# A change to a kernel

A Trainium2 kernel in Tile for eight cores. Each change is traced through the code before it is run; then its result is given, and at the end why.

## The inputs

From the reference program:

~~~python
kernel_name = 'mk_macaron_d1_jaxref_r4_37a46c'
_drawn_inputs = setup_float32
def setup_float32(seed: int=0):
    np.random.seed(seed)
    _w = jnp.asarray
    def _L0_attn_setup():
        import jax, jax.numpy as jnp
        import numpy as np
        H = 16
        def _split_heads(t):
            B, N, D = t.shape
            return t.reshape(B, N, H, D // H).transpose(0, 2, 1, 3)
        key = jax.random.key(0)
        ks = jax.random.split(key, 9)
        B, N, D = (4, 1024, 256)
        mk = lambda k, shape: jax.random.normal(k, shape, dtype=jnp.float32) * 0.02
        return {'x': jax.random.normal(ks[0], (B, N, D), dtype=jnp.float32), 'Wq': mk(ks[1], (D, D)), 'bq': mk(ks[2], (D,)), 'Wk': mk(ks[3], (D, D)), 'bk': mk(ks[4], (D,)), 'Wv': mk(ks[5], (D, D)), 'bv': mk(ks[6], (D,)), 'Wo': mk(ks[7], (D, D)), 'bo': mk(ks[8], (D,))}
    _L0_attn_in = _L0_attn_setup()
    def _L0_ffn_setup():
        import jax, jax.numpy as jnp
        import numpy as np
        E = 8
        K = 2
        CF = 1.25
        key = jax.random.key(0)
        kx, kr, kg, ku, kd = jax.random.split(key, 5)
        D, F = (256, 1024)
        x = jax.random.normal(kx, (4, 512, D), dtype=jnp.float32)
        router_w = 0.02 * jax.random.normal(kr, (E, D), dtype=jnp.float32)
        wg = jax.random.normal(kg, (E, D, F), dtype=jnp.float32) / np.sqrt(D)
        wu = jax.random.normal(ku, (E, D, F), dtype=jnp.float32) / np.sqrt(D)
        wd = jax.random.normal(kd, (E, F, D), dtype=jnp.float32) / np.sqrt(F)
        return {'x': x, 'router_w': router_w, 'wg': wg, 'wu': wu, 'wd': wd}
    _L0_ffn_in = _L0_ffn_setup()
    _d = {'L0_attn_x': _L0_attn_in['x'], 'L0_attn_Wq': _L0_attn_in['Wq'], 'L0_attn_bq': _L0_attn_in['bq'], 'L0_attn_Wk': _L0_attn_in['Wk'], 'L0_attn_bk': _L0_attn_in['bk'], 'L0_attn_Wv': _L0_attn_in['Wv'], 'L0_attn_bv': _L0_attn_in['bv'], 'L0_attn_Wo': _L0_attn_in['Wo'], 'L0_attn_bo': _L0_attn_in['bo'], 'L0_ffn_router_w': _L0_ffn_in['router_w'], 'L0_ffn_wg': _L0_ffn_in['wg'], 'L0_ffn_wu': _L0_ffn_in['wu'], 'L0_ffn_wd': _L0_ffn_in['wd']}
    _x0 = _d['L0_attn_x']
    _d['L0_attn_x'] = jax.random.normal(jax.random.fold_in(jax.random.key(0), 1), (4, 2048, 256), dtype=_x0.dtype)
    del _x0
    return _d
def setup_float32(seed=0):
    import zlib
    import numpy as np
    out = dict(_drawn_inputs(seed))
    spreads = {}
    factors = {'L0_attn_Wq': 26.057,
     'L0_attn_bq': 200.0,
     'L0_attn_Wv': 8.0,
     'L0_attn_bv': 5.917,
     'L0_attn_Wo': 6.276}
    for name, (base, spread) in spreads.items():
        noise = np.random.default_rng([zlib.crc32(name.encode()), seed]).standard_normal(out[name].shape)
        drawn = base * np.exp(spread * noise) if base else spread * noise
        out[name] = jnp.asarray(drawn.astype(out[name].dtype))
    for name, factor in factors.items():
        out[name] = (out[name] * factor).astype(out[name].dtype)
    return out
def setup_inputs():
    return {k: jnp.asarray(v).astype(jnp.bfloat16) for k, v in setup_float32(0).items()}
~~~

## The kernel

This version passes the check below.

~~~python
import math
import concourse.bass as bass
import concourse.tile as tile
from concourse import mybir
from concourse.libnrt import (
    TRN2_NUM_CORES_PER_NODE,
    PhysicalAddress,
    get_dma_mask_from_physical,
    logical_to_physical_core_id,
)
F32 = mybir.dt.float32
BF16 = mybir.dt.bfloat16
I32 = mybir.dt.int32
I16 = mybir.dt.int16
ALU = mybir.AluOpType
ACTF = mybir.ActivationFunctionType
AX = mybir.AxisListType
ET = mybir.EngineType
GROUPS = [list(range(8))]
S = 208
NP = 16
CAP = 1280.0
OOB = 4096
QS = (16 ** 0.5) ** (-0.25)
COARSE = 3
PASSES = 8
def input_shard_spec():
    return {"L0_attn_x": (("core_a", "core_b"), "hbm", None)}
def pipe(n, stages):
    for step in range(n + len(stages) - 1):
        for s in reversed(range(len(stages))):
            if 0 <= step - s < n:
                stages[s](step - s)
def kernel(tc, ins, outs):
    nc = tc.nc
    V, A, G, T = nc.vector, nc.scalar, nc.gpsimd, nc.tensor
    x_d = ins["L0_attn_x"]
    out = outs[0]
    pid = nc.partition_id()
    pools = []
    def pool(name, bufs, **kw):
        p = tc.tile_pool(name=name, bufs=bufs, **kw)
        pools.append(p)
        return p.__enter__()
    const = pool("const", 1)
    work = pool("work", 1)
    dram = pool("dram", 1, space=bass.MemoryType.DRAM)
    ps = pool("ps", 2, space=bass.MemoryType.PSUM)
    def psum(tag, shape, dt=F32, bufs=2):
        return ps.tile(shape, dt, name=tag, tag=tag, bufs=bufs)
    def wt(n, shape, dt=F32, bufs=1, tag=None):
        return work.tile(shape, dt, name=n, tag=tag or n, bufs=bufs)
    def table(name):
        tc.keep_in_program_order(A.preload_act_table_set(name))
    table("natural_log_exp_and_others")
    xb = const.tile([128, 8, 256], BF16, name="xb")
    xv = x_d.rearrange("a n d -> (a n) d").rearrange("(p t) d -> p t d", t=8)
    for c in range(2):
        nc.sync.dma_start(out=xb[:, 4 * c:4 * c + 4], in_=xv[:, 4 * c:4 * c + 4])
    rw = const.tile([8, 256], BF16, name="rw")
    nc.scalar.dma_start(out=rw[:], in_=ins["L0_ffn_router_w"][:, :])
    gate_d = dram.tile([8, 8], F32, name="gate_d")
    WG, WU, WD = [], [], []
    for e in range(8):
        WG.append(const.tile([128, 2, 1024], BF16, name=f"wg{e}"))
        WU.append(const.tile([128, 2, 1024], BF16, name=f"wu{e}"))
        WD.append(const.tile([128, 8, 256], BF16, name=f"wd{e}"))
    def load(e, which="gud"):
        for m in which:
            tile_ = {"g": WG, "u": WU, "d": WD}[m][e]
            nc.sync.dma_start(out=tile_[:], in_=ins["L0_ffn_w" + m][e].rearrange("(k p) n -> p k n", p=128))
    load(0)
    load(1, "gu")
    def iota(name, shape, pattern, base=0, cm=0, dt=F32):
        i = wt("iota_i", shape, I32, tag="k2", bufs=4)
        G.iota(i[:], pattern=pattern, base=base, channel_multiplier=cm)
        f = const.tile(shape, dt, name=name)
        G.tensor_copy(f[:], i[:])
        return f
    ident = const.tile([128, 128], BF16, name="ident")
    identf = const.tile([128, 128], F32, name="identf")
    rel = wt("rel", [128, 128], I32, tag="k1", bufs=7)
    with tc.high_priority():
        G.iota(rel[:], pattern=[[1, 128]], base=0, channel_multiplier=-1)
        V.tensor_scalar(ident[:], rel[:], 0.0, None, ALU.is_equal)
    V.tensor_scalar(identf[:], rel[:], 0.0, None, ALU.is_equal)
    tri = const.tile([128, 128], BF16, name="tri")
    V.tensor_scalar(tri[:], rel[:], 0.0, None, ALU.is_gt)
    ones = const.tile([128, 128], BF16, name="ones")
    V.memset(ones[:], 1.0)
    one = const.tile([128, 1], F32, name="one")
    V.memset(one[:], 1.0)
    eps = const.tile([128, 1], F32, name="eps")
    V.memset(eps[:], 1e-5)
    lnqs = const.tile([128, 1], F32, name="lnqs")
    V.memset(lnqs[:], math.log(QS))
    half = const.tile([128, 2, 128], BF16, name="half")
    V.memset(half[:], 0.0)
    V.memset(half[0:64, 0, :], 1.0)
    V.memset(half[64:128, 1, :], 1.0)
    rev = iota("rev", [128, 8, 8], [[0, 8], [-1, 8]], base=8)
    iota128 = iota("iota128", [128, 128], [[1, 128]], dt=BF16)
    iotaT = iota("iotaT", [128, 1, NP], [[0, 1], [1, NP]], base=1, dt=BF16)
    iotatok = const.tile([128, 8, 128], I16, name="iotatok")
    G.iota(iotatok[:], pattern=[[1, 8], [8, 128]], base=0, channel_multiplier=0)
    E256 = iota("E256", [128, 8, 8], [[256, 8], [0, 8]], base=128)
    vals = const.tile([128, 16, 3], BF16, name="vals")
    v_i = wt("v_i", [128, 3, 16], I32, tag="k1", bufs=7)
    G.iota(v_i[:, 0, :], pattern=[[0, 16]], base=0, channel_multiplier=8)
    G.iota(v_i[:, 1, :].rearrange("p (k t) -> p k t", k=2), pattern=[[0, 2], [1, 8]], base=0, channel_multiplier=0)
    G.iota(v_i[:, 2, :].rearrange("p (k t) -> p k t", k=2), pattern=[[1024, 2], [0, 8]], base=-OOB, channel_multiplier=0)
    G.tensor_copy(vals[:].rearrange("p j c -> p c j"), v_i[:])
    gridi = wt("gridi", [128, 4], I32)
    G.iota(gridi[:], pattern=[[1, 4]], base=1, channel_multiplier=0)
    g4 = wt("g4", [128, 4])
    V.tensor_copy(g4[:], gridi[:])
    V.tensor_scalar(g4[64:128], g4[64:128], 4.0, None, ALU.add)
    grids = const.tile([128, PASSES, 4], F32, name="grids")
    for r in range(PASSES):
        G.tensor_scalar(grids[:, r, :], g4[:], float(2.0 ** (-3 * (r + 1))), None, ALU.mult)
    hd = wt("hd", [128, 8, 16], I32, tag="k1", bufs=7)
    G.iota(hd[:], pattern=[[-16, 8], [0, 16]], base=0, channel_multiplier=1)
    bm1 = wt("bm1", [128, 8, 16], F32, tag="k1", bufs=7)
    bmask = const.tile([128, 8, 16], F32, name="bmask")
    bones = const.tile([128, 8, 16], BF16, name="bones")
    ew = [const.tile([128, 128], F32, name=f"ew{f}") for f in range(2)]
    thc = [const.tile([128, 8, 1], F32, name=f"thc{f}") for f in range(2)]
    thf = [const.tile([128, 8, 1], F32, name=f"thf{f}") for f in range(2)]
    every = const.tile([128, 8, 72], F32, name="every")
    rcv = [const.tile([128, 7, 512], BF16, name=f"rcv{c}") for c in range(4)]
    shared = [t[:] for t in (*ew, *thc, *thf, every, *rcv)]
    ccm = tc.collective(replica_groups=GROUPS, shared_outs=shared, sems=11)
    cc = ccm.__enter__()
    sems = list(cc.sems)
    rwT = const.tile([128, 2, 9], BF16, name="rwT")
    V.memset(rwT[:], 1.0 / 256)
    pr = psum("misc", [128, 2, 8], BF16)
    with tc.high_priority():
        for k in range(2):
            T.transpose(pr[:, k, :], rw[:, k * 128:(k + 1) * 128], ident[0:8, 0:8])
        V.tensor_copy(rwT[:, :, 0:8], pr[:])
    psr = psum("misc", [128, 8])
    for k in range(2):
        T.matmul(psr[:], lhsT=ones[:], rhs=rwT[:, k, 0:8], start=(k == 0), stop=(k == 1))
    sumrw = const.tile([128, 1, 8], F32, name="sumrw")
    V.tensor_copy(sumrw[:, 0, :], psr[:])
    x1 = const.tile([128, 8, 256], F32, name="x1")
    mv = const.tile([128, 8, 2], F32, name="mv")
    rstd = const.tile([128, 8, 1], F32, name="rstd")
    nb = const.tile([128, 8, 1], F32, name="nb")
    def tt(c):
        return slice(2 * c, 2 * c + 2)
    def moments(x, c):
        for t in (2 * c, 2 * c + 1):
            st = wt("st", [128, 6], bufs=2)
            V.bn_stats(st[:], x[:, t, :])
            V.bn_aggr(mv[:, t, :], st[:])
    def rsqrt(ts=slice(0, 8)):
        A.activation(rstd[:, ts, 0], mv[:, ts, 1], ACTF.Ln, bias=eps[:])
        A.activation(rstd[:, ts, 0], rstd[:, ts, 0], ACTF.Exp, scale=-0.5)
        V.scalar_tensor_tensor(nb[:, ts, 0], mv[:, ts, 0], -1.0, rstd[:, ts, 0], ALU.mult, ALU.mult)
    def stats(x, c):
        moments(x, c)
        rsqrt(tt(c))
    def normalize(x, xn, c, store=None):
        for t in (2 * c, 2 * c + 1):
            A.activation(xn[:, t, :], x[:, t, :], ACTF.Identity, bias=nb[:, t], scale=rstd[:, t])
        if store is not None:
            nc.scalar.dma_start(out=store[:].rearrange("(p t) d -> p t d", t=8)[:, tt(c)], in_=xn[:, tt(c)])
    class Ffn:
        pass
    def make(f):
        s = Ffn()
        s.f = f
        s.scat = []
        s.eo7 = []
        s.xn_d = dram.tile([1024, 256], BF16, name=f"xn_d{f}")
        s.w_d = dram.tile([1024, 1], F32, name=f"w_d{f}")
        s.y_d = dram.tile([2048, 256], BF16, name=f"y_d{f}")
        return s
    F = [make(0), make(1)]
    def router(s, lg, x, xn):
        f = s.f
        sm = lambda n, shape, dt=F32, tag=None: wt(n, shape, dt, tag=tag)
        z = sm("z", [128, 8, 8])
        l12 = sm("l12", [128, 2, 8, 1])
        oh = sm("oh", [128, 2, 8, 8])
        mi = sm("mi", [128, 2, 8, 1])
        o = sm("o", [128, 8, 8])
        lm = sm("lm", [128, 8, 8])
        with tc.high_priority():
            V.tensor_tensor(z[:], lg[:, :, 8:9].to_broadcast([128, 8, 8]), sumrw[:].to_broadcast([128, 8, 8]), ALU.mult)
            V.tensor_tensor(z[:], lg[:, :, 0:8], z[:], ALU.subtract)
            for k in range(2):
                cur = lm if k else z
                if k:
                    V.scalar_tensor_tensor(lm[:], oh[:, 0], -1e30, z[:], ALU.mult, ALU.add)
                V.tensor_reduce(l12[:, k, :, 0], cur[:], AX.X, ALU.max)
                V.tensor_tensor(o[:], cur[:], l12[:, k].to_broadcast([128, 8, 8]), ALU.is_ge)
                V.tensor_tensor(o[:], o[:], rev[:], ALU.mult)
                V.tensor_reduce(mi[:, k, :, 0], o[:], AX.X, ALU.max)
                V.tensor_tensor(oh[:, k], rev[:], mi[:, k].to_broadcast([128, 8, 8]), ALU.is_equal)
            e2 = sm("e2", [128, 8])
            V.tensor_tensor(e2[:], l12[:, 1, :, 0], l12[:, 0, :, 0], ALU.subtract)
            V.tensor_tensor(e2[:], e2[:], rstd[:, :, 0], ALU.mult)
            A.activation(e2[:], e2[:], ACTF.Exp)
            ex = sm("ex", [128, 8, 8])
            G.tensor_tensor(ex[:], z[:], l12[:, 0].to_broadcast([128, 8, 8]), ALU.subtract)
            G.tensor_tensor(ex[:], ex[:], rstd[:].to_broadcast([128, 8, 8]), ALU.mult)
            A.activation(ex[:], ex[:], ACTF.Exp)
            Z = sm("Z", [128, 8])
            V.tensor_reduce(Z[:], ex[:], AX.X, ALU.add)
            V.scalar_tensor_tensor(Z[:], Z[:], 1e-6, e2[:], ALU.mult, ALU.add)
            V.tensor_scalar(Z[:], Z[:], 1.0, None, ALU.add)
            wk = sm("wk", [128, 2, 8, 1])
            V.reciprocal(wk[:, 0, :, 0], Z[:])
            V.tensor_tensor(wk[:, 1, :, 0], wk[:, 0, :, 0], e2[:], ALU.mult)
        W2 = sm("W2", [128, 2, 8, 8], tag="s05")
        V.tensor_tensor(W2[:], oh[:], wk[:].to_broadcast([128, 2, 8, 8]), ALU.mult)
        W = sm("W", [128, 8, 8])
        V.tensor_tensor(W[:].rearrange("p e t -> p t e"), W2[:, 0], W2[:, 1], ALU.add)
        s.oh, s.wk = oh, wk
        tc.keep_in_program_order(A.preload_act_table(ACTF.Silu))
        pw = psum("misc", [64, 128])
        T.transpose(pw[:], W[:].rearrange("p e t -> p (e t)"), identf[:])
        mine = sm("mine", [64, 128], tag="s05")
        V.tensor_copy(mine[:], pw[:])
        inc = 0
        for h in range(2):
            inc += cc.remote_dma_broadcast_einops(ew[f][h * 64:h * 64 + 64], mine[:], remote_sem=sems[f],
                                                  rearrange="R (S t) c -> S (R t) c")
        cc.wait_inc(sems[f], inc, acquire=[ew[f][:]])
        for c in range(4):
            normalize(x, xn, c, s.xn_d)
        s.lo = sm("lo0", [128, 1])
        V.memset(s.lo[:], 1e-30)
        s.thr = wt("thr", [128, 4], bufs=2)
        V.tensor_copy(s.thr[:], grids[:, 0])
        for r in range(COARSE):
            search_a(s, r)
            search_b(s, r)
        inc = cc.remote_dma_broadcast_einops(thc[f][:], s.lo[:], remote_sem=sems[2 + f], repeat="R p f -> S p R f")
        cc.wait_inc(sems[2 + f], inc, acquire=[thc[f][:]])
        keep = sm("keep", [128, 8, 8], BF16)
        V.tensor_tensor(keep[:], W[:], thc[f][:].to_broadcast([128, 8, 8]), ALU.is_ge)
        pp = psum("misc", [128, 8, 8])
        T.matmul(pp[:], lhsT=tri[:], rhs=keep[:], start=True, stop=False)
        for j in range(1, 8):
            T.matmul(pp[:, :, j:8], lhsT=ones[:], rhs=keep[:, :, 0:8 - j], start=False, stop=(j == 7))
        sel = sm("sel", [128, 8, 8])
        V.scalar_tensor_tensor(sel[:], pp[:], float(S), keep[:], ALU.is_lt, ALU.mult)
        gs = sm("gs", [128, 8, 8])
        V.tensor_tensor(gs[:], pp[:], E256[:], ALU.add)
        V.tensor_tensor(gs[:], gs[:], sel[:], ALU.mult)
        gk = sm("gk", [128, 2, 8, 8], tag="s05")
        gi = sm("gi", [128, 16], I32)
        for k in range(2):
            V.tensor_tensor(gk[:, k], gs[:].rearrange("p e t -> p t e"), oh[:, k], ALU.mult)
        with nc.allow_low_precision(reason="integers below 2**24"):
            V.tensor_reduce(gi[:], gk[:].rearrange("p k t e -> p (k t) e"), AX.X, ALU.add)
        ti = sm("ti", [128, 16], I32)
        pi = sm("pi", [128, 16], I32)
        pf = sm("pf", [128, 16])
        V.tensor_scalar(pi[:], gi[:], 127, None, ALU.bitwise_and)
        V.tensor_scalar(ti[:], gi[:], 7, None, ALU.arith_shift_right)
        V.tensor_copy(pf[:], pi[:])
        oT = sm("oT", [128, 16, NP], BF16)
        V.tensor_tensor(oT[:], iotaT[:].to_broadcast([128, 16, NP]), ti[:].unsqueeze(2).to_broadcast([128, 16, NP]), ALU.is_equal)
        oP = wt("oP", [128, 16, 128], BF16)
        s.oP, s.oT = oP, oT
        lr = sm("lr", [128, 16, 3, NP], BF16)
        plist = psum("misc", [128, 3, NP])
        for h in range(2):
            js = slice(8 * h, 8 * h + 8)
            (G if h else V).tensor_tensor(lr[:, js], oT[:, js].unsqueeze(2).to_broadcast([128, 8, 3, NP]),
                                          vals[:, js].unsqueeze(3).to_broadcast([128, 8, 3, NP]), ALU.mult)
        npf = sm("npf", [128, 4])
        G.tensor_scalar(npf[:], pf[:, 12:16], -1.0, None, ALU.mult)
        for j in range(16):
            if j < 12:
                V.tensor_scalar(oP[:, j, :], iota128[:], pf[:, j:j + 1], None, ALU.is_equal)
            else:
                ab = wt("ab", [128, 128], BF16, tag="junk", bufs=2)
                A.activation(ab[:], iota128[:], ACTF.Abs, bias=npf[:, j - 12:j - 11])
                A.activation(oP[:, j, :], ab[:], ACTF.Relu, bias=one[:], scale=-1.0)
            T.matmul(plist[:], lhsT=oP[:, j, :], rhs=lr[:, j], start=(j == 0), stop=(j == 15))
        s.idi = sm("idi", [128, NP], I32)
        s.dsti = sm("dsti", [128, NP], I32)
        lst = sm("lst", [128, 3, NP])
        V.tensor_copy(lst[:], plist[:])
        V.tensor_tensor(s.idi[:], lst[:, 0, :], lst[:, 1, :], ALU.add)
        s.last = V.scalar_tensor_tensor(s.dsti[:], s.idi[:], float(OOB), lst[:, 2, :], ALU.add, ALU.add).ins
    def slot_weights(s):
        whl = wt("whl", [128, 2, 16], BF16)
        s.wh = wh = wt("wh", [128, 16])
        wkv = s.wk[:].rearrange("p k t o -> p (k t o)")
        V.tensor_scalar(wh[:], wkv, 0.5, None, ALU.mult)
        V.tensor_copy(whl[:, 0, :], wh[:])
        V.tensor_tensor(whl[:, 1, :], wh[:], whl[:, 0, :], ALU.subtract)
        lw = wt("lw", [128, 16, 2, NP], BF16, tag="lr")
        V.tensor_tensor(lw[:], s.oT[:].unsqueeze(2).to_broadcast([128, 16, 2, NP]),
                        whl[:].rearrange("p c j -> p j c").unsqueeze(3).to_broadcast([128, 16, 2, NP]), ALU.mult)
        pw2 = psum("misc", [128, 2, NP])
        for j in range(16):
            T.matmul(pw2[:], lhsT=s.oP[:, j, :], rhs=lw[:, j], start=(j == 0), stop=(j == 15))
        wl = wt("wl", [128, 2, NP])
        V.tensor_copy(wl[:], pw2[:])
        s.ws = wt("ws", [128, NP])
        V.tensor_tensor(s.ws[:], wl[:, 0, :], wl[:, 1, :], ALU.add)
    def search_a(s, r):
        cnt = wt("cnt", [128, 4], BF16, bufs=2)
        for j in range(4):
            junk = wt("junk", [128, 128], BF16, bufs=2)
            V.tensor_scalar(junk[:], ew[s.f][:], s.thr[:, j:j + 1], 0.0, ALU.is_ge, ALU.add, accum_out=cnt[:, j:j + 1])
        s.pc = psum("misc", [128, 8])
        for h in range(2):
            T.matmul(s.pc[:, 4 * h:4 * h + 4], lhsT=half[:, h, :], rhs=cnt[:], start=True, stop=True)
    def search_b(s, r):
        idx = wt("idx", [128, 1], bufs=2)
        junk2 = wt("junk2", [128, 8], bufs=2)
        if r + 1 < PASSES:
            base = wt("base", [128, 4], bufs=2)
            V.tensor_scalar(base[:], grids[:, r + 1], s.lo[:], None, ALU.add)
        V.tensor_scalar(junk2[:], s.pc[:], CAP, 0.0, ALU.is_ge, ALU.add, accum_out=idx[:])
        step = float(2.0 ** (-3 * (r + 1)))
        if r + 1 < PASSES:
            thr = wt("thr", [128, 4], bufs=2)
            V.scalar_tensor_tensor(thr[:], idx[:].to_broadcast([128, 4]), step, base[:], ALU.mult, ALU.add)
            s.thr = thr
        lo = wt(f"lo{r + 1}", [128, 1])
        V.scalar_tensor_tensor(lo[:], idx[:], step, s.lo[:], ALU.mult, ALU.add)
        s.lo = lo
    def send_theta(s):
        f = s.f
        inc = cc.remote_dma_broadcast_einops(thf[f][:], s.lo[:], remote_sem=sems[4 + f], repeat="R p f -> S p R f")
        cc.wait_inc(sems[4 + f], inc, acquire=[thf[f][:]])
    def flags(s):
        f = s.f
        tk = wt("tk", [128, 2, 8, 8], tag="s05")
        for k in range(2):
            V.tensor_tensor(tk[:, k], s.oh[:, k], thf[f][:].rearrange("p e o -> p o e").to_broadcast([128, 8, 8]), ALU.mult)
        th = wt("th", [128, 16])
        V.tensor_reduce(th[:], tk[:].rearrange("p k t e -> p (k t) e"), AX.X, ALU.add)
        s.kf = kf = wt("kf", [128, 16])
        V.tensor_tensor(kf[:], s.wk[:].rearrange("p k t o -> p (k t o)"), th[:], ALU.is_ge)
        w7 = wt("w7", [128, 2, 8])
        V.tensor_tensor(w7[:].rearrange("p k t -> p (k t)"), kf[:], s.wh[:], ALU.mult)
        V.tensor_tensor(w7[:], w7[:], s.oh[:, :, :, 7], ALU.mult)
        w7s = wt("w7s", [128, 8])
        V.tensor_tensor(w7s[:], w7[:, 0], w7[:, 1], ALU.add)
        nc.sync.dma_start(out=s.w_d[:].rearrange("(p t) o -> p (t o)", t=8), in_=w7s[:])
        s.w7 = wt("w7g", [128, 2])
        for i in range(2):
            n = 128 if i == 0 else S - 128
            G.indirect_dma_start(out=s.w7[0:n, i:i + 1], out_offset=None, in_=s.w_d[:],
                                 in_offset=bass.IndirectOffsetOnAxis(ap=s.idi[0:n, 14 + i:15 + i], axis=0))
        idv = wt("idv", [128, 2])
        V.tensor_scalar(idv[:], s.dsti[:, 14:16], float(OOB), 8192.0, ALU.is_ge, ALU.mult)
        V.tensor_tensor(idv[:], idv[:], s.idi[:, 14:16], ALU.add)
        s.oh7 = wt("oh7", [128, 2, 8, 128], BF16)
        for i in range(2):
            V.tensor_scalar(s.oh7[:, i], iotatok[:], idv[:, i:i + 1], None, ALU.is_equal)
    def diagonals(s):
        s.dg = wt("dg", [128, 2, 8, 128], BF16, tag="oP")
        for k in range(2):
            for t in range(8):
                V.tensor_scalar(s.dg[:, k, t, :], ident[:], s.kf[:, k * 8 + t:k * 8 + t + 1], None, ALU.mult)
    yt = {}
    def fetch(s, c):
        y = wt("yt", [128, 2, 2, 256], BF16, tag="k2", bufs=4)
        rd = (nc.sync if c % 2 == 0 else nc.scalar).dma_start(
            out=y[:], in_=s.y_d[:].rearrange("(k p t) d -> p k t d", k=2, t=8)[:, :, tt(c)])
        for name in s.scat:
            tc.add_manual_dep(rd.ins, name, mybir.DependencyInfo(mybir.DependencyClass.Sync, mybir.DependencyReason.DATA),
                              reason="reads the scattered rows")
        yt[c] = y
    def experts(s):
        xgTs = [None] * 8
        hs = [None] * 8
        grp = f"scat{s.f}"
        size = lambda i: 128 if i % 2 == 0 else S - 128
        def gather(e):
            s.xg = getattr(s, "xg", {})
            xg = wt("xg", [128, 2, 256], BF16, tag="k1", bufs=7)
            s.xg[e] = xg
            for i in (2 * e, 2 * e + 1):
                n = size(i)
                G.indirect_dma_start(out=xg[0:n, i % 2, :], out_offset=None, in_=s.xn_d[:],
                                     in_offset=bass.IndirectOffsetOnAxis(ap=s.idi[0:n, i:i + 1], axis=0))
        def trans(e):
            xgT = xgTs[e] = wt("xgT", [128, 2, S], BF16, bufs=3)
            for i in (2 * e, 2 * e + 1):
                n = size(i)
                p = psum("tr", [128, 2, 128], BF16)
                for k in range(2):
                    T.transpose(p[:, k, 0:n], s.xg[e][0:n, i % 2, k * 128:(k + 1) * 128], ident[0:n, 0:n])
                o = (i % 2) * 128
                A.copy(xgT[:, :, o:o + n], p[:, :, 0:n])
        def up(e):
            h = wt("h", [128, 8, S], BF16, bufs=2)
            hs[e] = h
            for fp in range(4):
                pg = psum("pg", [128, 2, S])
                pu = psum("pu", [128, 2, S])
                for (w, p) in ((WG[e], pg), (WU[e], pu)):
                    for f in range(2):
                        for k in range(2):
                            T.matmul(p[:, f, :], lhsT=w[:, k, (fp * 2 + f) * 128:(fp * 2 + f + 1) * 128],
                                     rhs=xgTs[e][:, k, :], start=(k == 0), stop=(k == 1))
                sg = wt("sg", [128, 2, S], BF16, bufs=2)
                A.activation(sg[:], pg[:], ACTF.Silu)
                V.tensor_tensor(h[:, fp * 2:fp * 2 + 2, :], sg[:], pu[:], ALU.mult)
        def down(e):
            for i in (2 * e, 2 * e + 1):
                n = size(i)
                o = (i % 2) * 128
                pe_ = psum("misc", [128, 256])
                for f in range(8):
                    T.matmul(pe_[0:n, :], lhsT=hs[e][:, f, o:o + n], rhs=WD[e][:, f, :], start=(f == 0), stop=(f == 7))
                eo = wt("eo", [128, 256], BF16, bufs=5)
                w = s.w7[0:n, i % 2:i % 2 + 1] if e == 7 else s.ws[0:n, i:i + 1]
                if i % 2 == 0:
                    V.tensor_scalar(eo[0:n, :], pe_[0:n, :], w, None, ALU.mult)
                else:
                    A.activation(eo[0:n, :], pe_[0:n, :], ACTF.Copy, scale=w)
                if e == 7:
                    s.eo7.append(eo)
                    continue
                w = G.indirect_dma_start(out=s.y_d[:], out_offset=bass.IndirectOffsetOnAxis(ap=s.dsti[0:n, i:i + 1], axis=0),
                                         in_=eo[0:n, :], in_offset=None, bounds_check=2047, oob_is_err=False)
                tc.declare_no_dep(w.ins, group=grp, reason="rows of different slots differ")
                tc.add_to_no_dep_group(grp, w.ins)
                s.scat.append(w.ins.name)
        gather(0)
        gather(1)
        if s.f == 0:
            gated(2, s.xg[1][0:1, 1, 0:2].bitcast(F32), later[0])
        gather(2)
        with tc.issue_after(s.last):
            slot_weights(s)
        trans(0)
        for e in range(8):
            if e < 7:
                trans(e + 1)
            if e + 3 < 8:
                gather(e + 3)
            up(e)
            if s.f == 0 and e < 4:
                gated(3 + e, hs[e][0:1, 0, 0:2].bitcast(F32), later[1 + e])
            if 0 < e < 7:
                down(e - 1)
            if e == 6:
                flags(s)
                down(6)
            r = COARSE + e
            if r < PASSES:
                search_a(s, r)
                search_b(s, r)
                if r == PASSES - 1:
                    send_theta(s)
        table("natural_log_exp_and_others")
        diagonals(s)
        for c in range(4):
            fetch(s, c)
        down(7)
    def combine(s, src, dst, c):
        p = psum("pu", [128, 2, 256])
        for j in range(2):
            for k in range(2):
                T.matmul(p[:, j, :], lhsT=s.dg[:, k, 2 * c + j, :], rhs=yt[c][:, k, j, :], start=(k == 0), stop=False)
            for i in range(2):
                n = 128 if i == 0 else S - 128
                T.matmul(p[:, j, :], lhsT=s.oh7[0:n, i, 2 * c + j, :], rhs=s.eo7[i][0:n, :], start=False, stop=(i == 1))
        V.tensor_tensor(dst[:, tt(c), :], p[:], src[:, tt(c), :], ALU.add)
    xn = wt("xn", [128, 8, 256], BF16)
    xT = wt("xT", [128, 2, 8, 128], BF16)
    pl = psum("misc", [128, 8, 9])
    def xt0(c):
        p = psum("tr", [128, 2, 2, 128], BF16)
        for k in range(2):
            for j in range(2):
                T.transpose(p[:, k, j, :], xb[:, 2 * c + j, k * 128:(k + 1) * 128], ident[:])
        A.copy(xT[:, :, tt(c), :], p[:])
    def lg0(c):
        for t in (2 * c, 2 * c + 1):
            for k in range(2):
                T.matmul(pl[:, t, :], lhsT=xT[:, k, t, :], rhs=rwT[:, k, :], start=(k == 0), stop=(k == 1))
    with tc.high_priority():
        pipe(4, [xt0, lg0])
    for c in range(4):
        moments(xb, c)
    rsqrt()
    router(F[0], pl, xb, xn)
    def gated(i, ap, fn):
        g = nc.sync.dma_start(out=gate_d[i:i + 1, 0:1], in_=ap)
        with tc.issue_after(g.ins):
            fn()
    wqv = {}
    bias = {}
    zero = const.tile([128, 256], BF16, name="zero")
    G.memset(zero[:], 0.0)
    def clear(s):
        nc.sync.dma_start(out=s.y_d[:].rearrange("(p z) d -> p z d", p=128),
                          in_=zero[:].unsqueeze(1).to_broadcast([128, 16, 256]))
    def loads_a():
        clear(F[0])
        load(1, "d")
    def loads_b():
        load(2)
        load(3, "gu")
    def loads_attn():
        for n in ("Wq", "Wv", "Wo"):
            wqv[n] = const.tile([128, 2, 256], BF16, name=n)
            nc.sync.dma_start(out=wqv[n][:], in_=ins["L0_attn_" + n].rearrange("(k p) n -> p k n", p=128))
        for n in ("bq", "bv", "bo"):
            bias[n] = const.tile([1, 1, 256], BF16, name=n)
            nc.sync.dma_start(out=bias[n][:, 0, :], in_=ins["L0_attn_" + n].rearrange("(a n) -> a n", a=1))
    later = [
        lambda: (load(3, "d"), load(4, "gu")),
        lambda: (load(4, "d"), load(5, "gu")),
        lambda: (load(5, "d"), load(6, "gu")),
        lambda: (load(6, "d"), load(7, "gu")),
        lambda: (load(7, "d"), loads_attn()),
    ]
    gated(0, ew[0][0:1, 0:1], loads_a)
    gated(1, thc[0][0:1, 0, :], loads_b)
    V.tensor_scalar(bm1[:], hd[:], 0.0, None, ALU.is_ge)
    V.scalar_tensor_tensor(bmask[:], hd[:], 16.0, bm1[:], ALU.is_lt, ALU.mult)
    V.tensor_copy(bones[:], bmask[:])
    lane = const.tile([128, 16], F32, name="lane")
    V.tensor_reduce(lane[:], identf[:].rearrange("p (h e) -> p e h", h=8), AX.X, ALU.add)
    experts(F[0])
    gated(7, yt[2][0:1, 0, 0, 0:2].bitcast(F32), lambda: clear(F[1]))
    v = [wt("v", [128, 4, 256], BF16, tag="h", bufs=2) for _ in range(2)]
    qT = wt("qT", [128, 2, 8, 128], BF16, tag="oP")
    eb, eT = {}, {}
    pk = wt("pk", [128, 2, 2, 18])
    def xtr(c):
        p = psum("tr", [128, 2, 2, 128], BF16)
        for k in range(2):
            for j in range(2):
                T.transpose(p[:, k, j, :], xn[:, 2 * c + j, k * 128:(k + 1) * 128], ident[:])
        A.copy(xT[:, :, tt(c), :], p[:])
    def proj(c):
        pq = psum("pg", [128, 2, 256])
        T.matmul(pq[:], lhsT=ones[0:1, :], rhs=bias["bq"][:].to_broadcast([1, 2, 256]), start=True, stop=False)
        for j in range(2):
            for k in range(2):
                T.matmul(pq[:, j, :], lhsT=xT[:, k, 2 * c + j, :], rhs=wqv["Wq"][:, k, :], start=False, stop=(j == 1 and k == 1))
        pv = psum("pu", [128, 2, 256])
        for j in range(2):
            for k in range(2):
                T.matmul(pv[:, j, :], lhsT=xT[:, k, 2 * c + j, :], rhs=wqv["Wv"][:, k, :], start=(k == 0), stop=(k == 1))
        pqh = pq[:].rearrange("p j (h d) -> p (j h) d", h=16)
        mx = wt("mx", [128, 32, 1], bufs=2)
        V.tensor_reduce(mx[:, :, 0], pqh, AX.X, ALU.max)
        q = wt("q", [128, 2, 256], tag="k2", bufs=4)
        V.tensor_tensor(q[:].rearrange("p j (h d) -> p (j h) d", h=16), pqh, mx[:].to_broadcast([128, 32, 16]), ALU.subtract)
        e = wt("eb", [128, 2, 256], BF16, tag="k1", bufs=7)
        A.activation(e[:], q[:], ACTF.Exp)
        eb[c] = e
        A.copy(v[c // 2][:, 2 * (c % 2):2 * (c % 2) + 2, :], pv[:])
    def norm(c):
        eh = eb[c][:].rearrange("p j (h d) -> p (j h) d", h=16)
        sm_ = wt("qsum", [128, 32, 1], bufs=2)
        V.tensor_reduce(sm_[:, :, 0], eh, AX.X, ALU.add)
        V.reciprocal(sm_[:, :, 0], sm_[:, :, 0])
        V.tensor_scalar(sm_[:, :, 0], sm_[:, :, 0], float(QS), None, ALU.mult)
        e = wt("eT", [128, 2, 256], BF16, tag="k1", bufs=7)
        G.tensor_tensor(e[:].rearrange("p j (h d) -> p (j h) d", h=16), eh, sm_[:].to_broadcast([128, 32, 16]), ALU.mult)
        eT[c] = e
    def qtr(c):
        p = psum("tr", [128, 2, 2, 128], BF16)
        for k in range(2):
            for j in range(2):
                T.transpose(p[:, k, j, :], eT[c][:, j, k * 128:(k + 1) * 128], ident[:])
        A.copy(qT[:, :, tt(c), :], p[:])
    nm, kT, kk = {}, {}, {}
    def odd(fn):
        return lambda c: fn(c // 2) if c % 2 else None
    def kmax(g):
        m = pk[:, g, :, 17]
        V.tensor_reduce(m, qT[:, :, 4 * g:4 * g + 4, :].rearrange("p k t n -> p k (t n)"), AX.X, ALU.max)
        nm[g] = wt("nm", [128, 2], bufs=2)
        V.tensor_scalar(nm[g][:], m, -1.0, None, ALU.mult)
    def kexp(g):
        kT[g] = wt("kT", [128, 2, 4, 128], BF16, tag="k2", bufs=4)
        for k in range(2):
            A.activation(kT[g][:, k], qT[:, k, 4 * g:4 * g + 4, :], ACTF.Exp, bias=nm[g][:, k:k + 1], accum_out=pk[:, g, k, 16:17])
    def ktr(g):
        p = psum("tr", [128, 2, 4, 128], BF16)
        for k in range(2):
            for j in range(4):
                T.transpose(p[:, k, j, :], kT[g][:, k, j, :], ident[:])
        kk[g] = wt("kk", [128, 2, 4, 128], BF16, tag="k2", bufs=4)
        A.copy(kk[g][:, 0], p[:, 0])
        V.tensor_copy(kk[g][:, 1], p[:, 1])
    def kctx(g):
        pc = psum("misc", [128, 2, 8, 16])
        for k in range(2):
            for j in range(4):
                T.matmul(pc[:, k], lhsT=kk[g][:, k, j, :], rhs=v[g][:, j, k * 128:(k + 1) * 128], start=(j == 0), stop=(j == 3))
        cm = wt("cm", [128, 2, 8, 16], tag="k1", bufs=7)
        V.tensor_tensor(cm[:], pc[:], bmask[:].unsqueeze(1).to_broadcast([128, 2, 8, 16]), ALU.mult)
        V.tensor_reduce(pk[:, g, :, 0:16], cm[:].rearrange("p k h e -> p k e h"), AX.X, ALU.add)
    l1s = wt("l1s", [128, 8, 9])
    bow = wt("bow", [128, 1, 9])
    lo_, xlT = {}, {}
    def xlo(c):
        xf = wt("xf", [128, 2, 256], tag="k2", bufs=4)
        lo_[c] = wt("xlo", [128, 2, 256], BF16, tag="k1", bufs=7)
        for j in range(2):
            t = 2 * c + j
            G.tensor_scalar(xf[:, j], x1[:, t, :], rstd[:, t], nb[:, t], ALU.mult, ALU.add)
        G.tensor_tensor(lo_[c][:], xf[:], xn[:, tt(c)], ALU.subtract)
    def xlt(c):
        p = psum("tr", [128, 2, 2, 128], BF16)
        for k in range(2):
            for j in range(2):
                T.transpose(p[:, k, j, :], lo_[c][:, j, k * 128:(k + 1) * 128], ident[:])
        xl = wt("xlT", [128, 2, 2, 128], BF16, tag="k1", bufs=7)
        A.copy(xl[:], p[:])
        pl2 = psum("misc", [128, 2, 8])
        for j in range(2):
            n = 0
            for k in range(2):
                for src in (xT[:, k, 2 * c + j, :], xl[:, k, j, :]):
                    T.matmul(pl2[:, j, :], lhsT=src, rhs=rwT[:, k, 0:8], start=(n == 0), stop=(n == 3))
                    n += 1
        A.copy(l1s[:, tt(c), 0:8], pl2[:])
    pipe(4, [lambda c: combine(F[0], xb, x1, c), lambda c: stats(x1, c), lambda c: normalize(x1, xn, c), xtr, xlo, proj, norm, xlt, qtr, odd(kmax), odd(kexp), odd(ktr), odd(kctx)])
    inc = cc.remote_dma_broadcast_einops(every[:], pk[:].rearrange("p g k c -> p (g k c)"), remote_sem=sems[6], repeat="R p f -> S p R f")
    cc.wait_inc(sems[6], inc, acquire=[every[:]])
    sd = wt("sd", [128, 8, 1])
    V.tensor_scalar(sd[:, :, 0], mv[:, :, 1], 1e-5, None, ALU.add)
    V.tensor_tensor(sd[:], sd[:], rstd[:], ALU.mult)
    V.tensor_tensor(l1s[:, :, 0:8], l1s[:, :, 0:8], sd[:].to_broadcast([128, 8, 8]), ALU.mult)
    lmn = wt("lgm", [128, 8, 8])
    V.tensor_tensor(lmn[:], mv[:, :, 0:1].to_broadcast([128, 8, 8]), sumrw[:].to_broadcast([128, 8, 8]), ALU.mult)
    V.tensor_tensor(l1s[:, :, 0:8], l1s[:, :, 0:8], lmn[:], ALU.add)
    V.tensor_copy(l1s[:, :, 8], mv[:, :, 0])
    bvc = wt("bvc", [128, 2, 16], BF16)
    pbv = psum("tr", [128, 2, 2], BF16)
    for k in range(2):
        T.transpose(pbv[:, k, 0:1], bias["bv"][:, 0, k * 128:(k + 1) * 128], ident[0:1, 0:1])
    for k in range(2):
        V.tensor_tensor(bvc[:, k, :], pbv[:, k, 0:1].to_broadcast([128, 16]), lane[:], ALU.mult)
    pbt = psum("misc", [128, 2, 16])
    T.matmul(pbt[:], lhsT=bones[:].rearrange("p h e -> p (h e)"), rhs=bvc[:], start=True, stop=True)
    bvT = wt("bvT", [128, 2, 16])
    V.tensor_scalar(bvT[:], pbt[:], float(QS), None, ALU.mult)
    pb = psum("pu", [128, 1, 256])
    T.matmul(pb[:], lhsT=ones[0:1, :], rhs=bias["bo"][:], start=True, stop=True)
    bob = wt("bob", [128, 1, 256], tag="k1", bufs=7)
    A.copy(bob[:], pb[:])
    for c in range(4):
        G.tensor_tensor(x1[:, tt(c), :], x1[:, tt(c), :], bob[:].to_broadcast([128, 2, 256]), ALU.add)
    pT = psum("tr", [128, 2, 2, 128], BF16)
    for k in range(2):
        for m in range(2):
            T.transpose(pT[:, m, k, :], wqv["Wo"][:, k, m * 128:(m + 1) * 128], ident[:])
    WoT = wt("WoT", [128, 2, 256], BF16, tag="k1", bufs=7)
    A.copy(WoT[:].rearrange("p m (k c) -> p m k c", k=2), pT[:])
    pR = psum("misc", [128, 2, 9])
    for k in range(2):
        for m in range(2):
            T.matmul(pR[:, k, :], lhsT=WoT[:, m, k * 128:(k + 1) * 128], rhs=rwT[:, m, :], start=(m == 0), stop=(m == 1))
    WoR = wt("WoR", [128, 2, 2, 9], BF16)
    V.tensor_copy(WoR[:, :, 0, :], pR[:])
    V.tensor_tensor(WoR[:, :, 1, :], pR[:], WoR[:, :, 0, :], ALU.subtract)
    bor = wt("bor", [128, 2, 1], BF16)
    pbo = psum("tr", [128, 2, 2], BF16)
    for k in range(2):
        T.transpose(pbo[:, k, 0:1], bias["bo"][:, 0, k * 128:(k + 1) * 128], ident[0:1, 0:1])
    V.tensor_copy(bor[:], pbo[:, :, 0:1])
    pbw = psum("misc", [128, 9])
    for k in range(2):
        T.matmul(pbw[:], lhsT=bor[:, k, :].to_broadcast([128, 128]), rhs=rwT[:, k, :], start=(k == 0), stop=(k == 1))
    V.tensor_copy(bow[:, 0, :], pbw[:])
    V.tensor_tensor(l1s[:], l1s[:], bow[:].to_broadcast([128, 8, 9]), ALU.add)
    pr2 = wt("pr2", [128, 4, 2, 18])
    V.tensor_copy(pr2[:].rearrange("p (r g) k c -> p r (g k c)", r=2), every[:, bass.ds((pid // 2) * 2, 2), :])
    mm = wt("mm", [128, 1, 2])
    V.tensor_reduce(mm[:, 0, :], pr2[:, :, :, 17].rearrange("p r k -> p k r"), AX.X, ALU.max)
    sc = wt("sc", [128, 4, 2, 1])
    V.tensor_tensor(sc[:, :, :, 0], pr2[:, :, :, 17], mm[:].to_broadcast([128, 4, 2]), ALU.subtract)
    A.activation(sc[:], sc[:], ACTF.Exp)
    V.tensor_tensor(pr2[:, :, :, 0:17], pr2[:, :, :, 0:17], sc[:].to_broadcast([128, 4, 2, 17]), ALU.mult)
    ct = wt("ct", [128, 2, 17])
    V.tensor_reduce(ct[:], pr2[:, :, :, 0:17].rearrange("p r k c -> p k c r"), AX.X, ALU.add)
    V.reciprocal(ct[:, :, 16], ct[:, :, 16])
    M = wt("M", [128, 2, 256], BF16)
    MR = wt("MR", [128, 2, 2, 9], BF16)
    cn = wt("cn", [128, 2, 16])
    V.tensor_tensor(cn[:], ct[:, :, 0:16], ct[:, :, 16:17].to_broadcast([128, 2, 16]), ALU.mult)
    V.scalar_tensor_tensor(cn[:], cn[:], float(QS), bvT[:], ALU.mult, ALU.add)
    bd = wt("bd", [128, 2, 8, 16], BF16)
    V.tensor_tensor(bd[:], bmask[:].unsqueeze(1).to_broadcast([128, 2, 8, 16]), cn[:].unsqueeze(2).to_broadcast([128, 2, 8, 16]), ALU.mult)
    pbd = psum("tr", [128, 2, 128], BF16)
    for k in range(2):
        T.transpose(pbd[:, k, :], bd[:, k].rearrange("p h e -> p (h e)"), ident[:])
    bT2 = wt("bT", [128, 2, 128], BF16)
    V.tensor_copy(bT2[:], pbd[:])
    for k in range(2):
        bT = bT2[:, k, :]
        pm = psum("misc", [128, 256])
        T.matmul(pm[:], lhsT=bT, rhs=wqv["Wo"][:, k, :], start=True, stop=True)
        A.copy(M[:, k, :], pm[:])
        pmr = psum("pu", [128, 2, 9])
        T.matmul(pmr[:, 0, :], lhsT=bT, rhs=WoR[:, k, 0, :], start=True, stop=False)
        T.matmul(pmr[:, 0, :], lhsT=bT, rhs=WoR[:, k, 1, :], start=False, stop=True)
        V.tensor_copy(MR[:, k, 0, :], pmr[:, 0, :])
        V.tensor_tensor(MR[:, k, 1, :], pmr[:, 0, :], MR[:, k, 0, :], ALU.subtract)
    pl3 = psum("misc", [128, 8, 2, 9])
    def rlog(t):
        for k in range(2):
            T.matmul(pl3[:, t], lhsT=qT[:, k, t, :], rhs=MR[:, k], start=(k == 0), stop=(k == 1))
    def outp(c):
        po = psum("pg", [128, 2, 256])
        for j in range(2):
            for k in range(2):
                T.matmul(po[:, j, :], lhsT=qT[:, k, 2 * c + j, :], rhs=M[:, k, :], start=(k == 0), stop=(k == 1))
        V.tensor_tensor(x1[:, tt(c), :], po[:], x1[:, tt(c), :], ALU.add)
    xn2 = wt("xn2", [128, 8, 256], BF16, tag="xn")
    lg2 = wt("lg2", [128, 8, 9])
    with tc.high_priority():
        for t in range(8):
            rlog(t)
        V.tensor_tensor(lg2[:], pl3[:, :, 0, :], l1s[:], ALU.add)
        V.tensor_tensor(lg2[:], pl3[:, :, 1, :], lg2[:], ALU.add)
    ss = wt("ss", [128, 4])
    m2 = wt("m2", [128, 4])
    for c in range(4):
        outp(c)
        if c < 2:
            moments(x1, c)
        else:
            for t in (2 * c, 2 * c + 1):
                sq = wt("sq", [128, 256], BF16, tag="k1", bufs=7)
                A.activation(sq[:], x1[:, t, :], ACTF.Square, accum_out=ss[:, t - 4:t - 3])
    V.tensor_copy(mv[:, 4:8, 0], lg2[:, 4:8, 8])
    V.tensor_tensor(m2[:], mv[:, 4:8, 0], mv[:, 4:8, 0], ALU.mult)
    V.scalar_tensor_tensor(mv[:, 4:8, 1], ss[:], 1.0 / 256, m2[:], ALU.mult, ALU.subtract)
    rsqrt()
    router(F[1], lg2, x1, xn2)
    experts(F[1])
    ob = wt("ob", [128, 8, 256], BF16, tag="xT")
    for c in range(4):
        combine(F[1], x1, ob, c)
    outv = out.rearrange("b n d -> (b n d)").rearrange("(r p t d) -> p r t d", r=8, p=128, t=8)
    for arm in tc.SwitchCoreId([ET.Pool, ET.SP, ET.Activation], n=TRN2_NUM_CORES_PER_NODE):
        rank = arm.logical % 8
        here = lambda r: logical_to_physical_core_id(arm.logical - rank + r, arm.node_id_4, trn_type="TRN2")
        mask = lambda r: get_dma_mask_from_physical(here(r), here(0))
        if rank:
            pa = PhysicalAddress.from_phys(here(0))
            for c in range(4):
                cc.remote_dma(rcv[c][:, rank - 1, :], ob[:, tt(c), :].rearrange("p t d -> p (t d)"), remote_sem=sems[7 + c],
                              pid=pa.pnc, routing_id=pa.rid, dma_engine_mask=mask(rank))
        else:
            total = sum(bin(mask(r)).count("1") for r in range(1, 8))
            for c in range(4):
                nc.sync.dma_start(out=outv[:, 0, tt(c), :], in_=ob[:, tt(c), :])
            for c in range(4):
                cc.wait_inc(sems[7 + c], total, acquire=[rcv[c][:]])
                nc.scalar.dma_start(out=outv[:, 1:8, tt(c), :], in_=rcv[c][:].rearrange("p r (t d) -> p r t d", t=2))
    ccm.__exit__(None, None, None)
    for p in reversed(pools):
        p.__exit__(None, None, None)
~~~

## The check

Each version is built for the chip and then run in the instruction-level simulator with its race detector on. The run must end, and the outputs must be finite and agree with the reference within bounds. A version can fail by a data race, a semaphore race, a deadlock, NaN or inf, wrong values, a read of memory that it has not written, or a refusal by the build. The simulator fills memory that was never written with NaN and refuses most reads of bytes that still belong to an earlier tile. Tile gives a tile its slot at its first write; tiles of one tag take their slots in the order in which the code first writes them, while other ready work may be reordered; a deadlock over slots is found when the kernel is built.

## Change 1, to the kernel above

~~~diff
--- before.py
+++ after.py
@@ -219,7 +219,7 @@
         V.tensor_tensor(W2[:], oh[:], wk[:].to_broadcast([128, 2, 8, 8]), ALU.mult)
         W = sm("W", [128, 8, 8])
         V.tensor_tensor(W[:].rearrange("p e t -> p t e"), W2[:, 0], W2[:, 1], ALU.add)
-        s.oh, s.wk = oh, wk
+        s.oh, s.wk, s.xn = oh, wk, xn
         tc.keep_in_program_order(A.preload_act_table(ACTF.Silu))
         pw = psum("misc", [64, 128])
         T.transpose(pw[:], W[:].rearrange("p e t -> p (e t)"), identf[:])
@@ -251,6 +251,7 @@
         V.scalar_tensor_tensor(sel[:], pp[:], float(S), keep[:], ALU.is_lt, ALU.mult)
         gs = sm("gs", [128, 8, 8])
         V.tensor_tensor(gs[:], pp[:], E256[:], ALU.add)
+        s.keep, s.sel = keep, sel
         V.tensor_tensor(gs[:], gs[:], sel[:], ALU.mult)
         gk = sm("gk", [128, 2, 8, 8], tag="s05")
         gi = sm("gi", [128, 16], I32)
@@ -307,6 +308,50 @@
         V.tensor_copy(wl[:], pw2[:])
         s.ws = wt("ws", [128, NP])
         V.tensor_tensor(s.ws[:], wl[:, 0, :], wl[:, 1, :], ALU.add)
+    def overflow(s):
+        s.over = wt("over", [128, 8, 8], BF16)
+        oc = wt("oc", [128, 1])
+        V.tensor_tensor(s.over[:], s.keep[:], s.sel[:], ALU.subtract)
+        V.tensor_reduce(oc[:], s.over[:], AX.XY, ALU.add)
+        po = psum("misc", [1, 1])
+        T.matmul(po[:], lhsT=oc[:], rhs=one[:], start=True, stop=True)
+        oi = wt("oi", [1, 1], I32)
+        V.tensor_copy(oi[:], po[:])
+        s.novf = nc.values_load(oi[0:1, 0:1], min_val=0, max_val=2048)
+    def spill(s):
+        with tc.If(s.novf > 0):
+            wo = wt("wo", [128, 2, 8, 8], tag="s05")
+            for k in range(2):
+                V.tensor_tensor(wo[:, k], s.oh[:, k], s.over[:].rearrange("p e t -> p t e"), ALU.mult)
+            wkh = wt("z", [128, 2, 8, 1])
+            V.tensor_scalar(wkh[:], s.wk[:], 0.5, None, ALU.mult)
+            V.tensor_tensor(wo[:], wo[:], wkh[:].to_broadcast([128, 2, 8, 8]), ALU.mult)
+            for c in range(4):
+                xo = wt("xo", [128, 2, 2, 128], BF16, tag="k1", bufs=7)
+                p = psum("tr", [128, 2, 2, 128], BF16)
+                for k in range(2):
+                    for j in range(2):
+                        T.transpose(p[:, k, j, :], s.xn[:, 2 * c + j, k * 128:(k + 1) * 128], ident[:])
+                V.tensor_copy(xo[:], p[:])
+                for e in range(8):
+                    ho = wt("ho", [128, 8, 256], BF16, tag="xT")
+                    for fp in range(4):
+                        pg = psum("pg", [128, 2, 256])
+                        pu = psum("pu", [128, 2, 256])
+                        for (w, q) in ((WG[e], pg), (WU[e], pu)):
+                            for f in range(2):
+                                for k in range(2):
+                                    T.matmul(q[:, f, :], lhsT=w[:, k, (fp * 2 + f) * 128:(fp * 2 + f + 1) * 128],
+                                             rhs=xo[:, k], start=(k == 0), stop=(k == 1))
+                        so = wt("so", [128, 2, 256], BF16, tag="k1", bufs=7)
+                        A.activation(so[:], pg[:], ACTF.Silu)
+                        V.tensor_tensor(ho[:, fp * 2:fp * 2 + 2, :], so[:], pu[:], ALU.mult)
+                    for j in range(2):
+                        pe_ = psum("misc", [128, 256])
+                        for f in range(8):
+                            T.matmul(pe_[:], lhsT=ho[:, f, j * 128:(j + 1) * 128], rhs=WD[e][:, f, :], start=(f == 0), stop=(f == 7))
+                        for k in range(2):
+                            V.scalar_tensor_tensor(yt[c][:, k, j, :], pe_[:], wo[:, k, 2 * c + j, e:e + 1], yt[c][:, k, j, :], ALU.mult, ALU.add)
     def search_a(s, r):
         cnt = wt("cnt", [128, 4], BF16, bufs=2)
         for j in range(4):
@@ -449,6 +494,8 @@
                 gated(3 + e, hs[e][0:1, 0, 0:2].bitcast(F32), later[1 + e])
             if 0 < e < 7:
                 down(e - 1)
+            if e == 1:
+                overflow(s)
             if e == 6:
                 flags(s)
                 down(6)
@@ -462,6 +509,7 @@
         diagonals(s)
         for c in range(4):
             fetch(s, c)
+        spill(s)
         down(7)
     def combine(s, src, dst, c):
         p = psum("pu", [128, 2, 256])
@@ -530,6 +578,7 @@
     lane = const.tile([128, 16], F32, name="lane")
     V.tensor_reduce(lane[:], identf[:].rearrange("p (h e) -> p e h", h=8), AX.X, ALU.add)
     experts(F[0])
+    xTa = wt("xTa", [128, 2, 8, 128], BF16, tag="xT")
     gated(7, yt[2][0:1, 0, 0, 0:2].bitcast(F32), lambda: clear(F[1]))
     v = [wt("v", [128, 4, 256], BF16, tag="h", bufs=2) for _ in range(2)]
     qT = wt("qT", [128, 2, 8, 128], BF16, tag="oP")
@@ -540,17 +589,17 @@
         for k in range(2):
             for j in range(2):
                 T.transpose(p[:, k, j, :], xn[:, 2 * c + j, k * 128:(k + 1) * 128], ident[:])
-        A.copy(xT[:, :, tt(c), :], p[:])
+        A.copy(xTa[:, :, tt(c), :], p[:])
     def proj(c):
         pq = psum("pg", [128, 2, 256])
         T.matmul(pq[:], lhsT=ones[0:1, :], rhs=bias["bq"][:].to_broadcast([1, 2, 256]), start=True, stop=False)
         for j in range(2):
             for k in range(2):
-                T.matmul(pq[:, j, :], lhsT=xT[:, k, 2 * c + j, :], rhs=wqv["Wq"][:, k, :], start=False, stop=(j == 1 and k == 1))
+                T.matmul(pq[:, j, :], lhsT=xTa[:, k, 2 * c + j, :], rhs=wqv["Wq"][:, k, :], start=False, stop=(j == 1 and k == 1))
         pv = psum("pu", [128, 2, 256])
         for j in range(2):
             for k in range(2):
-                T.matmul(pv[:, j, :], lhsT=xT[:, k, 2 * c + j, :], rhs=wqv["Wv"][:, k, :], start=(k == 0), stop=(k == 1))
+                T.matmul(pv[:, j, :], lhsT=xTa[:, k, 2 * c + j, :], rhs=wqv["Wv"][:, k, :], start=(k == 0), stop=(k == 1))
         pqh = pq[:].rearrange("p j (h d) -> p (j h) d", h=16)
         mx = wt("mx", [128, 32, 1], bufs=2)
         V.tensor_reduce(mx[:, :, 0], pqh, AX.X, ALU.max)
@@ -624,7 +673,7 @@
         for j in range(2):
             n = 0
             for k in range(2):
-                for src in (xT[:, k, 2 * c + j, :], xl[:, k, j, :]):
+                for src in (xTa[:, k, 2 * c + j, :], xl[:, k, j, :]):
                     T.matmul(pl2[:, j, :], lhsT=src, rhs=rwT[:, k, 0:8], start=(n == 0), stop=(n == 3))
                     n += 1
         A.copy(l1s[:, tt(c), 0:8], pl2[:])
~~~

### Trace

1. The hunks, in order.
 - `s.xn` and then `s.keep, s.sel` keep handles of existing tiles.
 - `overflow(s)` adds tags `over`, `oc`, `oi`, one `misc` PSUM tile [1,1], and `nc.values_load`.
 - `spill(s)` adds a `tc.If` body using tags `s05`, `z`, `k1`, `xT` in SBUF and `tr`, `pg`, `pu`, `misc` in PSUM; it updates `yt[c]`.
 - `experts` calls `overflow` at e == 1 and `spill` between the fetches and `down(7)`.
 - `xTa`, a second tile of tag `xT`, replaces `xT` in `xtr`, `proj` and `xlt`.
 - No semaphore of `cc` is touched.

2. Space. The pools are almost full, so sum bytes per partition, padded to 32.
 - const: weights 24 x 4096 = 98304; `rcv` 28672; `x1` 8192; `xb` 4096; `every` 2304; `iotatok` 2048; `Wq/Wv/Wo` 3072; biases 1536; `ew` 1024; the small ones (`rw`, `ident`, `identf`, `tri`, `ones`, `half`, `rev`, `iota128`, `E256`, `bmask`, `bones`, `zero` and the rest) 5120. Sum 154368.
 - work: `k2` 8192, `k1` 7168, `h` 6656, `oP`, `oh7`, `xn`, `xT` 16384, `eo` 2560, `xgT` 2496, `sg` 1664, `lr` 1536, `M` 1024, the rest about 10400. Sum about 58080.
 - Total about 212448. The Trainium skill, on SBUF size, leaves about 208 KiB usable.
 - New bytes: `over` 128, `oc` 32, `oi` 32, so 212640. It fits, by about 200 bytes.

3. Do the reused tags grow? `ho` [128,8,256] bf16 is 4096, equal to `xT` (2 x 8 x 128 x 2). `xo` and `so` are 1024, the `k1` size set by `cm` and `bob`. `wo` is 512 on `s05`, like `W2`. `wkh` is 64 on `z` of 256. None grows.

4. PSUM: `po` shares `misc`, and `pg`/`pu` at [128,2,256] F32 are 2048 bytes, one bank. Four tags by two buffers still make eight banks. Each added matmul writes at most 256 columns of one bank.

5. Is the accumulation in the spill sound? In `pg`, f = 0 runs k = 0 with start, k = 1 without, and only then f = 1 starts. The Trainium skill says of PSUM that a starting matmul clears the bank's bits but not its data, so the finished f = 0 half survives. `pe_` is one group of eight. No two groups are open together.

6. `overflow` operands. `keep` is bf16 0/1; `sel` is F32, and `is_lt` times `keep` gives 0/1, so `over` is exactly 0/1. The reduction writes F32 `oc`, so low precision does not arise. The matmul has `oc` [128,1] and `one` [128,1], both F32, written by the reduce and by the early memset; it yields one count in [0, 2048], which fits the declared bounds. `V.tensor_copy` moves PSUM to an SBUF int32, and the load reads `oi` from SBUF.

7. Are `keep` and `sel` still theirs at e == 1? Both tags have one buffer, and the next first write is in `router(F[1])`, after `experts(F[0])`. `over` has its last reader in `spill`, before that too. Closed by the order of the calls.

8. Can the load on every engine hang? It needs `oi`, hence `keep`, `sel`, a V chain and one matmul. All of this follows the router. At e = 1 the `misc` order is two `pe_` of `down(0)`, `po`, then `pc` of search 4; `pe_` is freed by the `eo` writes and `po` by the copy. SP's earlier gate DMAs wait on `hs[0]` and `hs[1]`, written before `overflow` in program order. Nothing ahead of the load depends on something behind it.

9. Spill, trip c = 0, e = 0. `xo` needs a `k1` slot: the eight `xg` tiles have been read by `trans(7)`, issued at e = 6, so slots come free. `xo` stays live for the eight experts while `so` rotates through the others. `ho` needs the single `xT` slot: in F[0] its holder `xT` was last read by `lg0`. fp = 0..3 write `ho` columns 0..7, all read by the two `pe_` groups. A middle trip, c = 2, e = 4, takes the slot after the previous `ho` was read. The last, c = 3, e = 7, reads `WD[7]`, loaded under gate 6.

10. Who holds `xT` afterwards? `xTa` is written first in the pipe after `experts(F[0])`. The old code wrote `xT` again in `xtr`, after `ho` would have taken its slot; the rename is what closes that. `xlt`, `proj` and `xtr` all use the new name, and `lg0` and `xt0`, earlier, the old one. In F[1], `ho` follows `xTa`'s last reads, and `ob` follows `ho`.

11. Shapes and values. `wo[:, k]` is (t, e), and `over` rearranged `p t e` matches; `wkh` broadcasts over e. The scalar `wo[:, k, 2c+j, e:e+1]` is an F32 [128,1]. The update has one PSUM tensor, `pe_`, and one SBUF tensor, `yt`, so the rule of one PSUM tensor input for the Vector engine holds. Rows with `over` 0 add zero times a finite FFN value. Overflowing rows were not scattered, and `clear` zeroed them; `dg` later applies the final threshold. The result is therefore the same or more complete.

12. Does `yt` race? Fetch DMAs write it before the `If`, V updates it inside, and `combine` and gate 7 read it afterwards; Tile sees the same tiles. `s.xn` is rewritten only by the pipe's `normalize`, after the spill. For F[1] it is `xn2`, which shares tag `xn` and is the last tile of that tag. All four `yt` hold the four `k2` slots, and the body takes no `k2` tile.

13. Silu in the body comes after `table("natural_log_exp_and_others")`. Would it use the wrong set? The Trainium skill's ScalarE page says a back-end pass puts a load before each activation that needs one. The kernel does not load Silu itself there; if no row overflows the body does not run at all. A remaining uncertainty, small.

14. No DMA, collective or remote increment sits inside the conditional, so cores that branch differently still meet the same `cc` counts.

15. Weighing. No fault was established. The riskiest access is `ho` in the single `xT` slot inside the conditional; `xTa = wt("xTa", [128, 2, 8, 128], BF16, tag="xT")` closes it. Space is tight but sums under the limit. A builder restriction on the conditional is the residual risk. The forecast is a pass.

Verdict before the run: it passes the check (chance of passing: 77 in 100).

### Result

The version passed the check.

## Why change 1 passed

A near version deadlocked:

~~~text
concourse.bass_interp.DeadlockException: Deadlock detected!
Tile ho_1538 (needed by I-1524, BassTileConditionalBlock from kernel.py::322) is waiting for a slot of tag 'xT' of pool 'work' (bufs=1); all of that tag's slots are held by xT_247.
If the tiles on a line above must be live at the same time, raise bufs= for their tag or give some of them another tag.
Core 0, ins I-3960, InstMatmult from kernel.py::464 deadlocked waiting for instruction I-3949, InstMatmult from kernel.py::352 to start in instruction I-3960
Core 0, ins I-3961, InstMatmult from kernel.py::464 deadlocked waiting for instruction I-3960, InstMatmult from kernel.py::464 to start in instruction I-3961
[cut]
~~~

From that version to this one:

~~~diff
--- before.py
+++ after.py
@@ -579,4 +579,5 @@
     V.tensor_reduce(lane[:], identf[:].rearrange("p (h e) -> p e h", h=8), AX.X, ALU.add)
     experts(F[0])
+    xTa = wt("xTa", [128, 2, 8, 128], BF16, tag="xT")
     gated(7, yt[2][0:1, 0, 0, 0:2].bitcast(F32), lambda: clear(F[1]))
     v = [wt("v", [128, 4, 256], BF16, tag="h", bufs=2) for _ in range(2)]
@@ -589,5 +590,5 @@
             for j in range(2):
                 T.transpose(p[:, k, j, :], xn[:, 2 * c + j, k * 128:(k + 1) * 128], ident[:])
-        A.copy(xT[:, :, tt(c), :], p[:])
+        A.copy(xTa[:, :, tt(c), :], p[:])
     def proj(c):
         pq = psum("pg", [128, 2, 256])
@@ -595,9 +596,9 @@
         for j in range(2):
             for k in range(2):
-                T.matmul(pq[:, j, :], lhsT=xT[:, k, 2 * c + j, :], rhs=wqv["Wq"][:, k, :], start=False, stop=(j == 1 and k == 1))
+                T.matmul(pq[:, j, :], lhsT=xTa[:, k, 2 * c + j, :], rhs=wqv["Wq"][:, k, :], start=False, stop=(j == 1 and k == 1))
         pv = psum("pu", [128, 2, 256])
         for j in range(2):
             for k in range(2):
-                T.matmul(pv[:, j, :], lhsT=xT[:, k, 2 * c + j, :], rhs=wqv["Wv"][:, k, :], start=(k == 0), stop=(k == 1))
+                T.matmul(pv[:, j, :], lhsT=xTa[:, k, 2 * c + j, :], rhs=wqv["Wv"][:, k, :], start=(k == 0), stop=(k == 1))
         pqh = pq[:].rearrange("p j (h d) -> p (j h) d", h=16)
         mx = wt("mx", [128, 32, 1], bufs=2)
@@ -673,5 +674,5 @@
             n = 0
             for k in range(2):
-                for src in (xT[:, k, 2 * c + j, :], xl[:, k, j, :]):
+                for src in (xTa[:, k, 2 * c + j, :], xl[:, k, j, :]):
                     T.matmul(pl2[:, j, :], lhsT=src, rhs=rwT[:, k, 0:8], start=(n == 0), stop=(n == 3))
                     n += 1
~~~

The place most likely to break is the single slot of tag `xT`. In the spill, `ho = wt("ho", [128, 8, 256], BF16, tag="xT")` must take that slot during `experts(F[0])`, while the kernel had one tile `xT` written by `xt0` before the router and again by `xtr` after `experts(F[0])`.

A slot is freed only after the last access to its tile. With `xtr`, `proj` and `xlt` still naming `xT`, that last access lies behind the conditional, and the conditional needs the slot. The near version's message says this: `ho_1538`, needed by the `BassTileConditionalBlock`, waits for a slot of tag `xT` with bufs=1, held by `xT_247`.

The differing lines are `xTa = wt("xTa", [128, 2, 8, 128], BF16, tag="xT")` and the uses renamed in the copy, the projections and `xlt`. The old tile now ends with the reads in `lg0`, `ho` follows, `xTa` comes after the spill, and in the second FFN the `ho` tiles precede `ob`. Tiles of one tag are first written in code order, and in that order each holder's last access precedes the next one's need.

The value path holds as well: `over` is `keep` minus `sel`, and the update `yt[c]` is made before `combine` reads it. Whether the conditional's body was taken in the run is not shown.

On a chip. No chip run of this version is shown, and a pass in the simulator leaves that open.

The trace in hindsight. The forecast was right. Steps 9 and 10 decided it: they name the old write of `xT` in `xtr` after `ho` and the rename that closes it, which is the near version's deadlock. Step 8's `misc` order at e = 1 is right: `down(0)` and `overflow(s)` come before the search, whose r is COARSE + 1 = 4. Step 2 does not list its small tiles, but the printed shapes, padded to 32 bytes, recount to its 5120 and 10400, so its margin is about 200 bytes; the accepted build agrees that the space suffices. The doubt about a builder restriction on the conditional is settled by the pass.

To carry over. When a conditional block borrows a one-buffer tag, check that the tag's earlier tile has no access after the block; if it has, raise `bufs=`, give one of the tiles another tag, or, where the later use writes its data anew, give it a new tile of that tag.
